# A change to a kernel

A Trainium2 kernel in raw Bass. Each change is traced through the code before it is run; then its result is given, and at the end why.

## The inputs

From the reference program:

~~~python
kernel_name = 'mk_dlrm_tower_d1_rec_r8_135d03'
~~~

The reference program's inputs, by name, type and shape:

~~~text
dense_ctx: float32 [1024, 16]
ids: int32 [1024, 50]
tbl_0: float32 [1000, 300]
tbl_1: float32 [12500, 300]
tbl_2: float32 [1000, 300]
tbl_3: float32 [1000, 300]
tbl_4: float32 [1250, 300]
tbl_5: float32 [12500, 300]
tbl_6: float32 [1250, 300]
tbl_7: float32 [1000, 300]
tbl_8: float32 [1250, 300]
tbl_9: float32 [12500, 300]
tbl_10: float32 [1000, 300]
tbl_11: float32 [12500, 300]
tbl_12: float32 [1250, 300]
tbl_13: float32 [1250, 300]
tbl_14: float32 [1250, 300]
tbl_15: float32 [1250, 300]
tbl_16: float32 [1000, 300]
tbl_17: float32 [1000, 300]
tbl_18: float32 [12500, 300]
tbl_19: float32 [1000, 300]
tbl_20: float32 [1000, 300]
tbl_21: float32 [1000, 300]
tbl_22: float32 [1250, 300]
tbl_23: float32 [1000, 300]
tbl_24: float32 [1000, 300]
tbl_25: float32 [1000, 300]
tbl_26: float32 [1250, 300]
tbl_27: float32 [1000, 300]
tbl_28: float32 [12500, 300]
tbl_29: float32 [1000, 300]
tbl_30: float32 [1000, 300]
tbl_31: float32 [1250, 300]
tbl_32: float32 [1000, 300]
tbl_33: float32 [1000, 300]
tbl_34: float32 [1000, 300]
tbl_35: float32 [1250, 300]
tbl_36: float32 [1250, 300]
tbl_37: float32 [1250, 300]
tbl_38: float32 [1000, 300]
tbl_39: float32 [1250, 300]
tbl_40: float32 [1000, 300]
tbl_41: float32 [1250, 300]
tbl_42: float32 [1250, 300]
tbl_43: float32 [1250, 300]
tbl_44: float32 [1000, 300]
tbl_45: float32 [1000, 300]
tbl_46: float32 [1250, 300]
tbl_47: float32 [1250, 300]
tbl_48: float32 [1250, 300]
tbl_49: float32 [1250, 300]
r_label_embedding: float32 [1024, 200, 300]
W_top1: float32 [216, 512]
b_top1: float32 [512]
W_top2: float32 [512, 256]
b_top2: float32 [256]
W_top3: float32 [256, 1]
L0_rec_w1: float32 [300, 8]
L0_rec_b1: float32 [8]
L0_rec_w2: float32 [8, 1]
L0_rec_w3: float32 [300, 8]
L0_rec_b3: float32 [8]
L0_rec_w4: float32 [8, 1]
L0_rec_w5: float32 [600, 300]
L0_rec_b5: float32 [300]
L0_rec_w6: float32 [300, 300]
L0_rec_b6: float32 [300]
L0_rec_w7: float32 [44850, 300]
L0_rec_b7: float32 [300]
L0_rec_w8: float32 [600, 300]
L0_rec_b8: float32 [300]
L0_rec_v: float32 [300, 4]
~~~

## The kernel

This version passes the check below. Parts that the changes do not touch are left out, as marked.

~~~python
from contextlib import ExitStack
import numpy as np
import concourse.bass as bass
from concourse import mybir
F32 = mybir.dt.float32
I32 = mybir.dt.int32
ALU = mybir.AluOpType
ACT = mybir.ActivationFunctionType
AX_X = mybir.AxisListType.X
P = 128
BATCH, FIELDS, EMB, LABELS, RANK, HIDDEN = 1024, 50, 300, 200, 4, 8
CTX, TOP1, TOP2 = 16, 512, 256
TILES = BATCH // P
PAD = float(-2 ** 32 + 1)
DISTANCES = EMB // 2
FINE = 5
COARSE = DISTANCES // FINE
THIRD = P // 3
LEFT = EMB - 2 * P - THIRD
PARTS = [(0, COARSE, 0), (3, 5, 0), (1, COARSE, 0), (2, 1, 0), (3, 5, 5)]
PART_AT = [0, 30, 35, 65, 66]
PHASE_ROWS = [P, P, COARSE * LEFT, 3 * THIRD]
UNITS = sum(n for _, n, _ in PARTS)
CHUNKS = UNITS * FINE
STAGGER = PART_AT[2]
STARTS = [UNITS * (t // 2) + STAGGER * (t % 2) for t in range(TILES)]
ENDS = [at + UNITS for at in STARTS]
TOTAL = ENDS[-1]
RING = 3
PLACES = 3
HH = 448
FG = 10
NFG = FIELDS // FG
HALF = FG
HALVES = 2 * NFG
SLAB = 8
SLABS = LABELS // SLAB
SLOTS = 3
X_SLOTS = FIELDS // SLAB
END_SLOTS = X_SLOTS + SLOTS
OUT8 = 3
DIAGS = 5
JUNK = 4
LAB_FIELDS = SLOTS * SLAB
QC, QCN = 120, 2 * EMB // 120
EC, ECN = 100, EMB // 100
ZW = LABELS + CTX
ZC, ZCN = ZW // 2, 2
M1, M2 = TOP1 // P, TOP2 // P
CONSTS = 16
FILLS = (FINE + 1) // 2
CHAIN = 8
HEAD_ABS = FG
def active(u):
    return sorted((t for t in range(TILES) if STARTS[t] <= u < ENDS[t]), key=lambda t: t % 2)
def part_of(u):
    return sum(u % UNITS >= at for at in PART_AT) - 1
def part_count(u):
    return u // UNITS * len(PARTS) + part_of(u)
def phase_of(u):
    phase, _, first = PARTS[part_of(u)]
    return phase, u % UNITS - PART_AT[part_of(u)] + first
def rows_of(u):
    return PHASE_ROWS[phase_of(u)[0]]
def begins_part(u):
    return u % UNITS in PART_AT
def slots_of(u):
    slots = [t % 2 for t in active(u)]
    return slots[0], len(slots)
def hh_at(t):
    return t % 2 * 2 + t // 2 % 2
def gathers(t):
    return 16 * FG * (t // 2 + 1)
def wsums_before(t):
    return t * 2 * FIELDS - (FIELDS if t else 0)
COST = {"dots": 39, "wsums": 46, "slab": 32, "mask": 15, "normalise": 10, "pooled": 10}
CROSS, UNIT, GATHER, LOAD_W7, LOAD_SLAB = (0, 7, 14), (0, 28, 55), 145, 20, 33
FIRST_CROSS, GATHERED = 120, -350
def pool_items(t):
    return ([("dots", t, h) for h in range(HALVES)] + [("mask", t, 0), ("normalise", t, 0)]
            + [("wsums", t, h) for h in range(HALVES)] + [("pooled", t, 0)])
def plan():
    before, items, tail = [], [[] for _ in range(TOTAL)], []
    pool_ticks, loads = {}, [(0, "w7", u) for u in range(RING)]
    pool = [item for t in range(1, TILES) for item in pool_items(t)]
    slabs = [("slab", t, s) for t in range(TILES) for s in range(SLABS)]
    now = c = npool = abs_tick = mask_at = normalise_at = 0
    begun, ended = {}, {-1: FIRST_CROSS, -2: 0, -3: 0}
    landed, weighed, slab_end, slab_ready, switch = {}, {}, [], {}, None
    gather_end = GATHERED
    for t, j in [(1, j) for j in range(NFG)] + [(2, 0), (2, 1)]:
        gather_end += 125
        landed[t, j] = gather_end + 20
    def slot_free(n):
        if switch is not None and n >= switch:
            if n < switch + X_SLOTS:
                return weighed[TILES - 1, HALVES - 1]
            return slab_end[n - END_SLOTS]
        return slab_end[n - SLOTS] if n >= SLOTS else weighed.get((1, HALVES - 1), 1e9)
    while c < TOTAL or len(slab_end) < len(slabs):
        u, nslab, due, held = c - 1, len(slab_end), 1e9, False
        if c < TOTAL:
            due = FIRST_CROSS if c < 2 else begun[c - 2] + 0.45 * UNIT[len(active(c - 2))]
            held = npool < len(pool) and c > STARTS[pool[npool][1]] - 8
            if now >= due and not held:
                now = max(now, ended[c - RING]) + CROSS[len(active(c))]
                begun[c] = max(ended[c - 1], now + 15)
                ended[c] = begun[c] + UNIT[len(active(c))]
                if c + RING < TOTAL:
                    loads.append((ended[c], "w7", c + RING))
                c += 1
                continue
        here = before if c == 0 else items[u] if c < TOTAL else tail
        item, at = None, 1e9
        if npool < len(pool):
            item = kind, t, h = pool[npool]
            at = landed.get((t, h // 2), 1e9) if kind == "dots" else 0
            if (kind == "mask" and u < mask_at or kind == "normalise" and u < normalise_at
                    or kind == "pooled" and t > 1 and u < STARTS[t - 1] - 4):
                at = due
        slab, slab_at = None, 1e9
        if nslab < len(slabs):
            slab = slabs[nslab]
            if nslab not in slab_ready and slot_free(nslab) < 1e9:
                free = slot_free(nslab)
                loads.append((free, "slab", nslab))
                slab_ready[nslab] = max(free + 45, slab_ready.get(nslab - 1, 0) + LOAD_SLAB
                                        + LOAD_W7 * (c < TOTAL))
            slab_at = slab_ready.get(nslab, 1e9)
            if c < TOTAL and u < ENDS[slab[1]] + 4:
                slab_at = max(slab_at, due)
        wanted = max(0, (u - UNITS - 4) * 172 // (TOTAL - UNITS - 7))
        urgent = False
        if item:
            left = sum(COST[kind] for kind, t, _ in pool[npool:] if t == item[1])
            urgent = held or left > (STARTS[item[1]] - 9 - u) * (UNIT[2] - CROSS[2]) * 0.8
        if item and at <= now and (urgent or nslab >= wanted or slab_at > now):
            pass
        elif slab and slab_at <= now and (nslab < wanted + 4 or c == TOTAL):
            item = slab
        elif not (item and at <= now):
            now = min(when for when in (1e9 if held else due, at, slab_at) if when > now)
            continue
        here.append(item)
        kind, t, h = item
        now += COST[kind]
        if kind == "slab":
            slab_end.append(now)
            continue
        npool += 1
        assert u <= STARTS[t] - 8, (item, u)
        if kind == "dots" and h % 2 == 0:
            for n in range(h // 2 * FG, (h // 2 + 1) * FG):
                if t > 1 or n >= HEAD_ABS:
                    abs_tick = max(abs_tick + 1, (u + 1) * FINE)
                    pool_ticks[abs_tick] = [("abs", t, n)]
        if kind == "dots" and h == HALVES - 1:
            pool_ticks.setdefault((u + 1) * FINE + 1, []).append(("exp_scores", t, 0))
            mask_at = max(u + 1, abs_tick // FINE + 1)
        if kind == "mask":
            pool_ticks.setdefault((u + 1) * FINE, []).append(("exp_softmax", t, 0))
            normalise_at = u + 2
        if kind == "wsums":
            weighed[t, h] = now
            if h % 2 and t + 1 < TILES and (t + 1, h // 2) not in landed:
                gather_end = max(gather_end, now) + GATHER
                landed[t + 1, h // 2] = gather_end + 25
        if kind == "pooled" and t == TILES - 1:
            switch = (nslab + 2 * SLOTS - 1) // SLOTS * SLOTS
    loads.sort(key=lambda load: load[0])
    return before, items, tail, pool_ticks, [load[1:] for load in loads], switch
BEFORE, ITEMS, TAIL, POOL_TICKS, LOADS, SWITCH = plan()
LABELLED = {item[1]: u for u in range(TOTAL) for item in ITEMS[u] if item[::2] == ("slab", SLABS - 1)}
ROWS_OF = {"dots": HALF, "slab": SLAB}
ROWS_BEFORE, _rows = {}, JUNK
for _item in [("dots", 0, h) for h in range(HALVES)] + BEFORE + [i for u in ITEMS for i in u] + TAIL:
    ROWS_BEFORE[_item] = _rows
    _rows += ROWS_OF.get(_item[0], 0)
def slab_slot(n):
    if n < SWITCH:
        return n % SLOTS, n // SLOTS + 1
    turn, slot = divmod(n - SWITCH + SLOTS, END_SLOTS)
    return slot, turn + (SWITCH // SLOTS if slot < SLOTS else 1)
def schedule():
    at = {}
    for u in range(1, TOTAL):
        if begins_part(u):
            first = u - (9 if phase_of(u)[0] == 2 else 5)
            for n in range(FILLS):
                at[(first + n) * FINE + 2] = ("fill", u, n)
    for t in range(TILES):
        if t:
            at[(STARTS[t] - 7) * FINE + 2] = ("qt", t, 0)
            at[(STARTS[t] - 6) * FINE + 2] = ("h", t, 0)
        if ENDS[t] < TOTAL:
            at[ENDS[t] * FINE + 4] = ("f7t", t, 0)
            at[ENDS[t] * FINE + 8] = ("out8", t, 0)
    late = []
    tops = ("zt", "h1", "h2", "y")
    for t in range(TILES):
        tick = (LABELLED.get(t, TOTAL) + 1) * FINE + 2
        taken = sorted(at)
        while any(tick - 4 < k < tick + 19 for k in taken):
            tick += 1
        if tick + 16 > TOTAL * FINE:
            late.append(t)
            continue
        for n, name in enumerate(tops):
            at[tick + 4 * n] = (name, t, 0)
    end = [("f7t", TILES - 1, 0), ("out8", TILES - 1, 0)] + [(name, t, 0) for t in late for name in tops]
    copies = {}
    for tick, (name, of, n) in sorted(at.items()):
        if name == "f7t":
            copies.setdefault(tick - 2, []).append(("f7s", of, 0))
        if name == "fill" and phase_of(of)[0] >= 2:
            copies.setdefault(tick - 2, []).append(("dup", of, n))
        copies.setdefault(tick + (2 if name == "fill" else 3), []).append((name, of, n))
    return at, end, copies
BURSTS, END_BURSTS, COPIES = schedule()
def dlrm_tower(nc, ids, tables, labels, ctx_in, w_score, b_rep, w5, b5, w6, b67_in, w7, w8, b8,
               v_i, v_j, top1, bias1, top2, bias2, top3, ident_in, y_out):
    with ExitStack() as ctx:
        def sb(name, shape, dt=F32):
            return ctx.enter_context(nc.sbuf_tensor(name, shape, dt))
        def ps(name, shape):
            return ctx.enter_context(nc.psum_tensor(name, shape, F32))
        def sem(name):
            return ctx.enter_context(nc.semaphore(name))
# ... lines 229 to 233 left out
        bias1_sb = sb("bias1_sb", [P, M1])
        top2_sb = sb("top2_sb", [P, M1, TOP2])
        bias2_sb = sb("bias2_sb", [P, M2])
        top3_sb = sb("top3_sb", [P, M2])
        pads = sb("pads", [P, FIELDS])
        g_all = sb("g_all", [P, CHUNKS])
        score_u = sb("score_u", [P, 2, EMB + 1])
        narrow = sb("narrow", [1, 3 * EMB + 2 * P])
        b5_sb = narrow[:, 0:EMB]
        bias8 = narrow[:, EMB:2 * EMB]
        b8_sb = narrow[:, 2 * EMB:3 * EMB]
        ones = narrow[:, 3 * EMB:3 * EMB + P]
        y_sb = narrow[:, 3 * EMB + P:3 * EMB + 2 * P]
        ids_sb = sb("ids_sb", [P, TILES, FIELDS], I32)
        x = sb("x", [P, FIELDS, EMB])
        absum = sb("absum", [P, FIELDS])
        columns = sb("columns", [P, 4, 2])
        top, ntop, exsum, rsum = (columns[:, i, :] for i in range(4))
        abs_junk = sb("abs_junk", [P, 2, EMB], mybir.dt.bfloat16)
        score = sb("score", [P, 2, FIELDS])
        empty = sb("empty", [P, FIELDS], I32)
        ex = sb("ex", [P, 2, FIELDS])
        qa = sb("qa", [P, 2, 2, EMB])
        q = sb("q", [P, 2 * EMB])
        hh = sb("hh", [P, 4, HH])
        fine = sb("fine", [P, PLACES, FINE, 2 * P])
        dup = sb("dup", [P, 2, 2, P])
        picked = sb("picked", [P, RING, 2, P])
        prod = sb("prod", [P, RING, FINE, 2 * P])
        w7_sb = sb("w7_sb", [P, RING, FINE * EMB])
        out8 = sb("out8", [P, OUT8, EMB])
        big = sb("big", [P, 2 * ECN * P])
        small = sb("small", [P, EMB])
        qt = big[0:QC, 0:QCN * P]
        f7t, ht = (big[0:EC, n * ECN * P:(n + 1) * ECN * P] for n in range(2))
# ... lines 269 to 275 left out
        lab_flat = lab[:].rearrange("p k e -> p (k e)")
        at = [0]
        def early(rows, *dims):
            n = int(np.prod(dims))
            at[0] += n
            view = lab_flat[0:rows, LAB_FIELDS * EMB - at[0]:LAB_FIELDS * EMB - at[0] + n]
            return view.rearrange("p (a b) -> p a b", a=dims[0]) if len(dims) == 2 else view
        score_w = early(HIDDEN, 2, EMB + 1)
        score_v = early(HIDDEN, 2, P)
# ... lines 285 to 287 left out
        junk = sb("junk", [P, JUNK, EMB])
        z = sb("z", [P, TILES, ZW])
        acc = ps("acc", [P, 3, 512])
        coarse = ps("coarse", [P, 2, 512])
# ... lines 292 to 297 left out
        ids_loaded = sem("ids_loaded")
        gathered = [[sem(f"gathered{parity}_{j}") for j in range(NFG)] for parity in range(2)]
        abs_done = sem("abs_done")
        rows_done = sem("rows_done")
        exp1_done = sem("exp1_done")
        chain = sem("chain")
        ntop_ready = sem("ntop_ready")
        exp2_done = sem("exp2_done")
        wsum_done = sem("wsum_done")
        diag_ready = sem("diag_ready")
        diag_used = sem("diag_used")
        halves_added = sem("halves_added")
        q_ready = sem("q_ready")
# ... lines 311 to 325 left out
        def row_of(t, n):
            return lab[:, n, :] if t == 1 and n < LAB_FIELDS else x[:, n, :]
        def slab_place(slot):
            if slot < SLOTS:
                return lab[:, slot * SLAB:(slot + 1) * SLAB, :]
            return x[:, (slot - SLOTS) * SLAB:(slot - SLOTS + 1) * SLAB, :]
        def hh_cols(u, start, *tail):
            tiles = active(u)
            cols = hh[:, bass.ds(hh_at(tiles[0]), 1), bass.ds(start, 1)]
            step = hh_at(tiles[-1]) - hh_at(tiles[0])
            return bass.AP(tensor=cols.tensor, offset=cols.offset,
                           ap=[list(cols.ap[0]), [max(step, 1) * HH, len(tiles)]]
                           + [list(dim) for dim in tail])
        HEAD_BURSTS = [("qt", 0, 0), ("h", 0, 0)] + [("fill", 0, n) for n in range(FILLS)]
        steps_in_order = HEAD_BURSTS + [BURSTS[tick] for tick in sorted(BURSTS)] + END_BURSTS
        Q_TURNED = {t: 3 + steps_in_order.index(("qt", t, 0)) for t in range(TILES)}
        class Steps:
            def __init__(self):
                self.pe = self.copied = self.fine = self.out8 = 0
            def copy(self, name, u, n):
                if name == "fill":
                    self.fine += 1
                elif name == "out8":
                    self.out8 += 1
                elif name == "dup":
                    self.copied += len(range(2 * n, min(2 * n + 2, FINE)))
                else:
                    self.copied += {"f7s": 1, "qt": 2, "h": 2, "f7t": 2, "zt": 1, "h1": M1, "h2": M2,
                                    "y": 1}[name]
        block = ctx.enter_context(nc.Block())
        @block.sync
        def _(sp):
# ... lines 358 to 361 left out
            for dst, src in ((ident[:], ident_in), (w5_sb[:], w5), (b5_sb, b5), (w6t, w6), (b67, b67_in),
# ... lines 363 to 366 left out
                sp.dma_start(dst, src).then_inc(consts, 16)
            for kind, n in LOADS:
                if kind == "w7":
                    if n >= RING:
                        sp.wait_ge(unit_used, n - RING + 1)
                    sp.dma_start(w7_sb[:, n % RING, :], w7[n % UNITS]).then_inc(w7_loaded[n % RING], 16)
                    continue
                slot, _ = slab_slot(n)
                t, s = divmod(n, SLABS)
                if n < SLOTS:
                    sp.wait_ge(wsum_done, wsums_before(1) + 2 * SLAB * (n + 1))
                elif SWITCH <= n < SWITCH + X_SLOTS:
                    sp.wait_ge(wsum_done, wsums_before(TILES))
                else:
                    held = n - SLOTS if n < SWITCH else n - END_SLOTS
                    sp.wait_ge(rows_done, ROWS_BEFORE["slab", held // SLABS, held % SLABS] + SLAB)
                sp.dma_start(slab_place(slot).rearrange("p k e -> p (k e)"),
                             label_rows[t, :, s * SLAB * EMB:(s + 1) * SLAB * EMB]
                             ).then_inc(slab_loaded[slot], 16)
        @block.gpsimd
        def _(pool):
            pool.dma_start(ids_sb[:], ids.rearrange("(t p) n -> p t n", p=P)).then_inc(ids_loaded, 16)
            pool.wait_ge(ids_loaded, 16)
            def gather(t, n):
                pool.indirect_dma_start(
                    out=row_of(t, n), out_offset=None, in_=tables[n],
                    in_offset=bass.IndirectOffsetOnAxis(ap=ids_sb[:, t, n:n + 1], axis=0)
                ).then_inc(gathered[t % 2][n // FG], 16)
            for n in range(FIELDS):
                gather(0, n)
            pool.wait_ge(copied, ECN + 2)
            for n in range(LAB_FIELDS):
                gather(1, n)
            for n in range(LAB_FIELDS, FIELDS):
                if n == LAB_FIELDS or n % FG == 0:
                    used = (n // FG + 1) * FG
                    pool.wait_ge(wsum_done, used)
                    pool.wait_ge(diag_used, used)
                gather(1, n)
            pool.wait_ge(wsum_done, FIELDS)
            pool.wait_ge(diag_used, FIELDS)
            for t in range(2, TILES):
                for n in range(FIELDS):
                    if t > 2 and n % FG == 0 or t == 2 and n >= LAB_FIELDS and (n == LAB_FIELDS or n % FG == 0):
                        pool.wait_ge(wsum_done, wsums_before(t - 1) + 2 * FG * (n // FG + 1))
                    gather(t, n)
            for t in (TILES - 2, TILES - 1):
                for j in range(NFG):
                    pool.wait_ge(gathered[t % 2][j], gathers(t))
        @block.vector
        def _(dve):
            dve.memset(ones, 1.0).then_inc(filled, 1)
            dve.memset(pads[:], PAD).then_inc(filled, 1)
            for r in range(JUNK):
                dve.memset(junk[:, r, :], 0.0).then_inc(rows_done, 1)
            dve.wait_ge(consts, 16 * CONSTS)
            dve.tensor_tensor(v_rows[:, 0, :], v_rows[:, 0, :], v_rows[:, 1, :],
                              ALU.mult).then_inc(g_ready, 1)
            dve.wait_ge(g_ready, 1)
            dve.tensor_reduce(g_all[:], v_rows[:, 0, :].rearrange("p (n r) -> p n r", r=RANK),
                              AX_X, ALU.add).then_inc(g_ready, 1)
            dve.wait_ge(g_ready, 2)
            dve.wait_ge(filled, 2)
            dve.wait_ge(copied, 1)
            def row(count, in0, in1, out):
                dve.wait_ge(rows_done, count - JUNK + 1)
                dve.scalar_tensor_tensor(junk[:, count % JUNK, :], in0, 1.0, in1, ALU.mult, ALU.mult,
                                         accum_out=out).then_inc(rows_done, 1)
            def dots(t, half):
                if half % 2 == 0:
                    dve.wait_ge(gathered[t % 2][half // 2], gathers(t))
                for i in range(HALF):
                    n, head = (half * HALF + i) // 2, i % 2
                    row(ROWS_BEFORE["dots", t, half] + i, row_of(t, n), score_u[:, head, 0:EMB],
                        score[:, head, n:n + 1])
            def then(t, k):
                dve.wait_ge(chain, t * CHAIN + k)
            def mask(t):
                dve.wait_ge(abs_done, FIELDS * (t + 1))
                dve.tensor_scalar(empty[:], absum[:], 0.0, None, ALU.is_equal).then_inc(chain, 1)
                dve.wait_ge(exp1_done, 2 * (t + 1))
                then(t, 1)
                dve.memset(rsum, 0.0).then_inc(chain, 1)
                for head in range(2):
                    dve.copy_predicated(score[:, head, :], empty[:], pads[:]).then_inc(chain, 1)
                then(t, 4)
                dve.tensor_reduce(top, score[:], AX_X, ALU.max).then_inc(chain, 1)
                then(t, 5)
                dve.tensor_scalar(ntop, top, -1.0, None, ALU.mult).then_inc(ntop_ready, 1)
            def normalise(t):
                dve.wait_ge(exp2_done, 2 * (t + 1))
                dve.reciprocal(rsum, exsum).then_inc(chain, 1)
                then(t, 6)
                for head in range(2):
                    dve.tensor_scalar(ex[:, head, :], ex[:, head, :], rsum[:, head:head + 1], None,
                                      ALU.mult).then_inc(chain, 1)
                then(t, 8)
            def weigh(t, k, n, head, part):
                if k < 4:
                    dve.tensor_scalar(part, row_of(t, n), ex[:, head, n:n + 1], None,
                                      ALU.mult).then_inc(wsum_done, 1)
                else:
                    dve.wait_ge(wsum_done, wsums_before(t) + k - 3)
                    dve.scalar_tensor_tensor(part, row_of(t, n), ex[:, head, n:n + 1], part,
                                             ALU.mult, ALU.add).then_inc(wsum_done, 1)
            def wsums(t, half):
                for k in range(half * HALF, (half + 1) * HALF):
                    weigh(t, k, k // 2, k % 2, qa[:, k // 2 % 2, k % 2, :])
            def pooled(t):
                dve.wait_ge(wsum_done, wsums_before(t + 1))
                dve.wait_ge(pe_step, Q_TURNED[t - 1])
                dve.tensor_tensor(q[:].rearrange("p (h e) -> p h e", h=2), qa[:, 0], qa[:, 1],
                                  ALU.add).then_inc(q_ready, 1)
                dve.wait_ge(q_ready, t + 1)
            def wsums_even():
                for k in range(FIELDS):
                    weigh(0, k, k // 2 * 2, k % 2, qa[:, k // 2 % 2, k % 2, :])
            def pooled_with():
                dve.wait_ge(wsum_done, FIELDS)
                dve.tensor_tensor(qa[:, 0], qa[:, 0], qa[:, 1], ALU.add).then_inc(halves_added, 1)
                dve.wait_ge(halves_added, 1)
                dve.wait_ge(diag_used, FIELDS)
                dve.tensor_tensor(q[:].rearrange("p (h e) -> p h e", h=2),
                                  qa[:, 0], heads[:, :, 0:EMB], ALU.add).then_inc(q_ready, 1)
                dve.wait_ge(q_ready, 1)
            def cross(u):
# ... lines 493 to 502 left out
                dve.tensor_tensor(prod[0:rows, u % RING, :, slot * P:(slot + n) * P],
                                  fine[0:rows, part_count(u) % PLACES, :, slot * P:(slot + n) * P],
                                  window, ALU.mult).then_inc(cross_ready, 1)
            def slab(t, s):
                if s == 0:
                    dve.wait_ge(out8_ready, t + 1)
                slot, loads = slab_slot(t * SLABS + s)
                dve.wait_ge(slab_loaded[slot], 16 * loads)
                for k in range(SLAB):
                    row(ROWS_BEFORE["slab", t, s] + k, slab_place(slot)[:, k, :], out8[:, t % OUT8, :],
                        z[:, t, s * SLAB + k:s * SLAB + k + 1])
            def take(items):
                for kind, t, n in items:
                    if kind == "dots":
                        dots(t, n)
                    elif kind == "mask":
                        mask(t)
                    elif kind == "normalise":
                        normalise(t)
                    elif kind == "wsums":
                        wsums(t, n)
                    elif kind == "pooled":
                        pooled(t)
                    elif kind == "slab":
                        slab(t, n)
# ... lines 528 to 539 left out
        def _(pe):
            steps = Steps()
            def done(ins):
                ins.then_inc(pe_step, 1)
                steps.pe += 1
            def after_copies():
                pe.wait_ge(copied, steps.copied)
                if steps.fine:
                    pe.wait_ge(fine_ready, steps.fine)
                if steps.out8:
                    pe.wait_ge(out8_ready, steps.out8)
            def turn_coarse(u):
                pe.wait_ge(picked_ready, u + 1)
                if u >= 2:
                    pe.wait_ge(cross_ready, u - 1)
                rows = rows_of(u)
                for t in active(u):
                    last = pe.transpose(coarse[0:rows, u % 2, t % 2 * P:(t % 2 + 1) * P],
                                        picked[:, u % RING, t % 2, 0:rows], ident[:])
                last.then_inc(coarse_ready, 1)
            def turn_fine(u, n):
                phase, _ = phase_of(u)
                rows = PHASE_ROWS[phase]
                for m in range(2 * n, min(2 * n + 2, FINE)):
                    for t in active(u):
                        dst = misc[0:rows, (m % 2 * 2 + t % 2) * P:(m % 2 * 2 + t % 2 + 1) * P]
                        if phase < 2:
                            start = (EMB, P)[phase] - m
                            last = pe.transpose(dst, hh[:, hh_at(t), start:start + P], ident[:])
                        else:
                            last = pe.transpose(dst, dup[:, m % 2, t % 2, 0:rows], ident[:])
                done(last)
            def scratch(t):
                return acc[:, t % 3, :]
            def turn_q(t):
                pe.wait_ge(q_ready, t + 1)
                for c in range(QCN):
                    dst = scratch(t)[0:QC, c * P:(c + 1) * P] if c < 4 else misc[0:QC, 0:P]
                    last = pe.transpose(dst, q[:, c * QC:(c + 1) * QC], ident[:])
                done(last)
            def make_h(t):
                dst = scratch(t)[:, 0:EMB]
                for c in range(QCN):
                    pe.matmul(dst, qt[:, c * P:(c + 1) * P], w5_sb[:, c, :], start=c == 0, stop=False)
                done(pe.matmul(dst, ones, b5_sb, start=False, stop=True))
            def turn_f7(t):
                for c in range(ECN):
                    pe.transpose(scratch(t)[0:EC, c * P:(c + 1) * P], f7s[:, c * EC:(c + 1) * EC], ident[:])
                for c in range(ECN):
                    last = pe.transpose(misc[0:EC, c * P:(c + 1) * P],
                                        hh[:, hh_at(t), c * EC:(c + 1) * EC], ident[:])
                done(last)
            def make_out8(t):
                dst = scratch(t)[:, 0:EMB]
                for c in range(ECN):
                    pe.matmul(dst, ht[:, c * P:(c + 1) * P], w68[:, c, :], start=c == 0, stop=False)
                    pe.matmul(dst, f7t[:, c * P:(c + 1) * P], w8_sb[:, c, :], start=False, stop=False)
                done(pe.matmul(dst, ones, bias8, start=False, stop=True))
            def turn_z(t):
                pe.wait_ge(rows_done, ROWS_BEFORE["slab", t, SLABS - 1] + SLAB)
                for c in range(ZCN):
                    last = pe.transpose(misc[0:ZC, c * P:(c + 1) * P], z[:, t, c * ZC:(c + 1) * ZC], ident[:])
                done(last)
            def make_h1(bank):
                for m in range(M1):
                    for c in range(ZCN):
                        last = pe.matmul(acc[:, bank, m * P:(m + 1) * P], top1_sb[:, c, m * P:(m + 1) * P],
                                         zt[:, c * P:(c + 1) * P], start=c == 0, stop=c == ZCN - 1)
                done(last)
            def make_h2():
                for m in range(M2):
                    for c in range(M1):
                        last = pe.matmul(misc[:, m * P:(m + 1) * P], top2_sb[:, c, m * P:(m + 1) * P],
                                         h1t[:, c * P:(c + 1) * P], start=c == 0, stop=c == M1 - 1)
                done(last)
            def make_y():
                for c in range(M2):
                    last = pe.matmul(misc[0:1, 0:P], top3_sb[:, c:c + 1], h2t[:, c * P:(c + 1) * P],
                                     start=c == 0, stop=c == M2 - 1)
                done(last)
# ... lines 620 to 662 left out
            for k in range(FIELDS):
                n, head = k // 2 * 2 + 1, k % 2
                pe.wait_ge(diag_ready, k + 1)
                pe.matmul(heads[:, head, 0:EMB], diag[:, k % DIAGS, :], x[:, n, :],
                          start=k < 2, stop=k >= FIELDS - 2).then_inc(diag_used, 1)
            for name, of, n in HEAD_BURSTS:
                burst(name, of, n, 0)
# ... lines 670 to 692 left out
        def _(act):
            steps = Steps()
            def turned():
                steps.pe += 1
                act.wait_ge(pe_step, steps.pe)
            def copy(out, in_, func=ACT.Copy, **kw):
                act.activation(out, in_, func, **kw).then_inc(copied, 1)
            def pick_window(u):
                phase, k = phase_of(u)
# ... lines 702 to 705 left out
                else:
                    start, windows, width = ((2 * P + THIRD, COARSE, LEFT), (2 * P, 3, THIRD))[phase - 2]
                    cols = hh_cols(u, start + windows * FINE * k + 1, [FINE, windows], [1, width])
                    out = out[:, :, 0:windows * width].rearrange("p t (k n) -> p t k n", k=windows)
                if u >= RING:
                    act.wait_ge(coarse_ready, u - RING + 1)
                act.activation(out, cols, ACT.Copy).then_inc(picked_ready, 1)
            def repeat_fine(u, n):
                phase, _ = phase_of(u)
                slot, tiles = slots_of(u)
                start, width = ((2 * P + THIRD, LEFT), (2 * P, THIRD))[phase - 2]
                times = PHASE_ROWS[phase] // width
                for m in range(2 * n, min(2 * n + 2, FINE)):
                    cols = hh_cols(u, start - m, [0, times], [1, width])
                    copy(dup[:, m % 2, slot:slot + tiles, 0:times * width].rearrange(
                        "p t (k n) -> p t k n", k=times), cols)
            def copy_fine(u, n):
                rows = rows_of(u)
                slot, tiles = slots_of(u)
                ms = range(2 * n, min(2 * n + 2, FINE))
                made = misc[0:rows, 0:len(ms) * 2 * P].rearrange("p (m b) -> p m b", b=2 * P)
                act.activation(fine[0:rows, part_count(u) % PLACES, ms[0]:ms[-1] + 1,
                                    slot * P:(slot + tiles) * P],
                               made[:, :, slot * P:(slot + tiles) * P], ACT.Copy).then_inc(fine_ready, 1)
            def respond(name, of, n, bank):
                made = steps.copied
                if name == "f7s":
                    act.wait_ge(unit_used, ENDS[of])
                    copy(f7s, acc[:, of % 3, 0:EMB])
                elif name == "dup":
                    repeat_fine(of, n)
                else:
                    turned()
                if name == "fill":
# ... lines 740 to 743 left out
                elif name == "h":
                    copy(hh[:, hh_at(of), 0:EMB], acc[:, of % 3, 0:EMB])
                    copy(hh[:, hh_at(of), EMB:HH], acc[:, of % 3, 0:HH - EMB])
                    act.wait_ge(copied, made + 2)
                elif name == "f7t":
                    copy(f7t, acc[0:EC, of % 3, 0:ECN * P])
                    copy(ht, misc[0:EC, 0:ECN * P])
                elif name == "out8":
                    if of >= OUT8:
                        act.wait_ge(rows_done, ROWS_BEFORE["slab", of - OUT8, SLABS - 1] + SLAB)
                    act.activation(out8[:, of % OUT8, :], acc[:, of % 3, 0:EMB],
                                   ACT.Copy).then_inc(out8_ready, 1)
                elif name == "zt":
# ... lines 757 to 763 left out
                        copy(h2t[:, m * P:(m + 1) * P], misc[:, m * P:(m + 1) * P], ACT.Relu,
                             bias=bias2_sb[:, m:m + 1])
                elif name == "y":
                    if of:
                        act.wait_ge(y_stored, 16 * of)
                    copy(y_sb, misc[0:1, 0:P])
                    act.wait_ge(copied, made + 1)
                    act.dma_start(y_out[of * P:(of + 1) * P, :].rearrange("b o -> o b"),
                                  y_sb).then_inc(y_stored, 16)
                steps.copy(name, of, n)
            def sum_abs(t, n):
                act.wait_ge(gathered[t % 2][n // FG], gathers(t))
                if FIELDS * t + n >= 2:
                    act.wait_ge(abs_done, FIELDS * t + n - 1)
                act.activation(abs_junk[:, n % 2, :], row_of(t, n), ACT.Abs,
                               accum_out=absum[:, n:n + 1]).then_inc(abs_done, 1)
            def exp_scores(t):
                act.wait_ge(rows_done, ROWS_BEFORE["dots", t, HALVES - 1] + HALF)
                for head in range(2):
                    act.activation(score[:, head, :], score[:, head, :], ACT.Exp,
                                   bias=score_u[:, head, EMB:EMB + 1]).then_inc(exp1_done, 1)
            def exp_softmax(t):
                act.wait_ge(ntop_ready, t + 1)
                for head in range(2):
                    act.activation(ex[:, head, :], score[:, head, :], ACT.Exp,
                                   bias=ntop[:, head:head + 1],
                                   accum_out=exsum[:, head:head + 1]).then_inc(exp2_done, 1)
            def make_diags():
                act.wait_ge(chain, CHAIN)
                for k in range(FIELDS):
                    n, head = k // 2 * 2 + 1, k % 2
                    if k >= DIAGS:
                        act.wait_ge(diag_used, k - DIAGS + 1)
                    act.activation(diag[:, k % DIAGS, :], ident[:], ACT.Copy,
                                   scale=ex[:, head, n:n + 1]).then_inc(diag_ready, 1)
            turned()
            copy(score_u[:], heads[:, :, 0:EMB + 1])
            act.wait_ge(consts, 16 * CONSTS)
            turned()
            for m in range(ECN):
                copy(w68[:, m, :], acc[0:EC, m, 0:EMB])
            copy(bias8, misc[0:1, 0:EMB])
            steps.copied += ECN + 2
            for n in range(FIELDS):
                sum_abs(0, n)
            exp_scores(0)
            exp_softmax(0)
            make_diags()
            for n in range(HEAD_ABS // 2):
                sum_abs(1, n)
            for name, of, n in HEAD_BURSTS:
                respond(name, of, n, 0)
                if name == "qt":
                    for n in range(HEAD_ABS // 2, HEAD_ABS):
                        sum_abs(1, n)
                if name == "h":
                    for u in range(RING):
                        pick_window(u)
            act.wait_ge(g_ready, 2)
            for u in range(TOTAL):
                rows = rows_of(u)
                slot, n = slots_of(u)
                act.wait_ge(cross_ready, u + 1)
                for m in range(FINE):
                    chunk = prod[0:rows, u % RING, m, slot * P:(slot + n) * P]
                    pair = u % UNITS * FINE + m
                    act.activation(chunk, chunk, ACT.Copy,
                                   scale=g_all[0:rows, pair:pair + 1]).then_inc(chunk_ready, 1)
                    if m == 1 and u + RING < TOTAL:
                        pick_window(u + RING)
                    tick = u * FINE + m
                    for name, of, i in COPIES.get(tick, ()):
                        respond(name, of, i, (max(t for t in range(TILES) if STARTS[t] <= u) + 1) % 3)
                    for name, t, i in POOL_TICKS.get(tick, ()):
                        if name == "abs":
                            sum_abs(t, i)
                        elif name == "exp_scores":
                            exp_scores(t)
                        elif name == "exp_softmax":
                            exp_softmax(t)
            respond("f7s", TILES - 1, 0, 0)
            for name, of, n in END_BURSTS:
                respond(name, of, n, TILES % 3)
            act.wait_ge(y_stored, 16 * TILES)
def pair_order():
    u, m, p = np.meshgrid(np.arange(UNITS), np.arange(FINE), np.arange(P), indexing="ij")
    phase, k0 = (np.array([phase_of(unit)[n] for unit in range(UNITS)])[u] for n in range(2))
    k = np.choose(phase, [k0, k0, p // LEFT, 3 * k0 + p // THIRD])
    d = FINE * k + m + 1
    i = (np.choose(phase, [p, P + p, 2 * P + THIRD + p % LEFT, 2 * P + p % THIRD]) - m) % EMB
    j = (i + d) % EMB
    lo, hi = np.minimum(i, j), np.maximum(i, j)
    once = (p < np.choose(phase, PHASE_ROWS)) & ~((d == DISTANCES) & (i >= DISTANCES))
    return lo, hi, once
_OUT = ((BATCH, 1), "float32")
def kernel(**inputs):
# ... lines 860 to 867 left out
    def pair_rows(idx):
        out = np.zeros((UNITS, FINE, P, RANK), np.float32)
        out[once] = a["L0_rec_v"][idx[once]]
        return out.transpose(2, 0, 1, 3).reshape(P, -1)
    def split(w, rows):
        return w.reshape(-1, rows, w.shape[-1]).transpose(1, 0, 2)
    def columns(b, rows):
        return b.reshape(-1, rows).T
# ... lines 876 to 896 left out
    for name, array in arrays.items():
        array = np.ascontiguousarray(array)
        sent[f"in_{name}"] = array
        aps[name] = nc.dram_tensor(f"in_{name}", array.shape, mybir.dt.from_np(array.dtype),
                                   kind="ExternalInput").ap()
    shape, dtype = _OUT
    y = nc.dram_tensor("out_y", shape, mybir.dt.from_np(np.dtype(dtype)), kind="ExternalOutput").ap()
# ... lines 904 to 910 left out
~~~

## The check

Each version is built for the chip and then run in the instruction-level simulator with its race detector on. The run must end, and the outputs must be finite and agree with the reference within bounds. A version can fail by a data race, a semaphore race, a deadlock, NaN or inf, wrong values, a read of memory that it has not written, or a refusal by the build. The simulator fills memory that was never written with NaN and refuses most reads of bytes that still belong to an earlier tile.

## Change 1, to the kernel above

~~~diff
--- before.py
+++ after.py
@@ -17,22 +17,22 @@
 COARSE = DISTANCES // FINE
 THIRD = P // 3
 LEFT = EMB - 2 * P - THIRD
-PARTS = [(0, COARSE, 0), (3, 5, 0), (1, COARSE, 0), (2, 1, 0), (3, 5, 5)]
-PART_AT = [0, 30, 35, 65, 66]
+PARTS = [(0, COARSE), (2, 1), (3, COARSE // 3), (1, COARSE)]
+PART_AT = [0, 30, 31, 41]
 PHASE_ROWS = [P, P, COARSE * LEFT, 3 * THIRD]
-UNITS = sum(n for _, n, _ in PARTS)
+UNITS = sum(n for _, n in PARTS)
 CHUNKS = UNITS * FINE
-STAGGER = PART_AT[2]
+STAGGER = PART_AT[3]
 STARTS = [UNITS * (t // 2) + STAGGER * (t % 2) for t in range(TILES)]
 ENDS = [at + UNITS for at in STARTS]
 TOTAL = ENDS[-1]
 RING = 3
 PLACES = 3
 HH = 448
-FG = 10
+FG = 5
 NFG = FIELDS // FG
-HALF = FG
-HALVES = 2 * NFG
+HALF = 2 * FG
+HALVES = NFG
 SLAB = 8
 SLABS = LABELS // SLAB
 SLOTS = 3
@@ -50,7 +50,7 @@
 CONSTS = 16
 FILLS = (FINE + 1) // 2
 CHAIN = 8
-HEAD_ABS = FG
+HEAD_ABS = 2 * FG
 def active(u):
     return sorted((t for t in range(TILES) if STARTS[t] <= u < ENDS[t]), key=lambda t: t % 2)
 def part_of(u):
@@ -58,8 +58,7 @@
 def part_count(u):
     return u // UNITS * len(PARTS) + part_of(u)
 def phase_of(u):
-    phase, _, first = PARTS[part_of(u)]
-    return phase, u % UNITS - PART_AT[part_of(u)] + first
+    return PARTS[part_of(u)][0], u % UNITS - PART_AT[part_of(u)]
 def rows_of(u):
     return PHASE_ROWS[phase_of(u)[0]]
 def begins_part(u):
@@ -73,23 +72,23 @@
     return 16 * FG * (t // 2 + 1)
 def wsums_before(t):
     return t * 2 * FIELDS - (FIELDS if t else 0)
-COST = {"dots": 39, "wsums": 46, "slab": 32, "mask": 15, "normalise": 10, "pooled": 10}
-CROSS, UNIT, GATHER, LOAD_W7, LOAD_SLAB = (0, 7, 14), (0, 28, 55), 145, 20, 33
-FIRST_CROSS, GATHERED = 120, -350
-def pool_items(t):
-    return ([("dots", t, h) for h in range(HALVES)] + [("mask", t, 0), ("normalise", t, 0)]
-            + [("wsums", t, h) for h in range(HALVES)] + [("pooled", t, 0)])
+COST = {"dots": 40, "wsums": 45, "slab": 32, "mask": 15, "normalise": 8, "pooled": 9}
+CROSS, UNIT, GATHER, LOAD_W7, LOAD_SLAB = (0, 8, 14), (0, 29, 57), 70, 20, 33
+FIRST_CROSS, GATHERED, FIRST_GATHER, PACE = 85, -410, 63, 75
 def plan():
     before, items, tail = [], [[] for _ in range(TOTAL)], []
     pool_ticks, loads = {}, [(0, "w7", u) for u in range(RING)]
-    pool = [item for t in range(1, TILES) for item in pool_items(t)]
+    dots = [("dots", t, h) for t in range(1, TILES) for h in range(HALVES)]
+    rest = [item for t in range(1, TILES) for item in
+            [("mask", t, 0), ("normalise", t, 0)] + [("wsums", t, h) for h in range(HALVES)] + [("pooled", t, 0)]]
     slabs = [("slab", t, s) for t in range(TILES) for s in range(SLABS)]
-    now = c = npool = abs_tick = mask_at = normalise_at = 0
+    now = c = abs_tick = normalise_at = 0
+    mask_at = {}
     begun, ended = {}, {-1: FIRST_CROSS, -2: 0, -3: 0}
     landed, weighed, slab_end, slab_ready, switch = {}, {}, [], {}, None
     gather_end = GATHERED
-    for t, j in [(1, j) for j in range(NFG)] + [(2, 0), (2, 1)]:
-        gather_end += 125
+    for t, j in [(1, j) for j in range(NFG)] + [(2, j) for j in range(LAB_FIELDS // FG)]:
+        gather_end += FIRST_GATHER
         landed[t, j] = gather_end + 20
     def slot_free(n):
         if switch is not None and n >= switch:
@@ -101,7 +100,7 @@
         u, nslab, due, held = c - 1, len(slab_end), 1e9, False
         if c < TOTAL:
             due = FIRST_CROSS if c < 2 else begun[c - 2] + 0.45 * UNIT[len(active(c - 2))]
-            held = npool < len(pool) and c > STARTS[pool[npool][1]] - 8
+            held = bool(rest) and c > STARTS[rest[0][1]] - 8
             if now >= due and not held:
                 now = max(now, ended[c - RING]) + CROSS[len(active(c))]
                 begun[c] = max(ended[c - 1], now + 15)
@@ -112,12 +111,16 @@
                 continue
         here = before if c == 0 else items[u] if c < TOTAL else tail
         item, at = None, 1e9
-        if npool < len(pool):
-            item = kind, t, h = pool[npool]
-            at = landed.get((t, h // 2), 1e9) if kind == "dots" else 0
-            if (kind == "mask" and u < mask_at or kind == "normalise" and u < normalise_at
+        if rest:
+            item, at = rest[0], 0
+            kind, t, h = item
+            if (kind == "mask" and u < mask_at.get(t, 1e9) or kind == "normalise" and u < normalise_at
                     or kind == "pooled" and t > 1 and u < STARTS[t - 1] - 4):
                 at = due
+        if dots and dots[0][1] <= rest[0][1] + 1:
+            when = landed.get(dots[0][1:], 1e9)
+            if dots[0][1] == rest[0][1] or at > now and when <= now:
+                item, at = dots[0], when
         slab, slab_at = None, 1e9
         if nslab < len(slabs):
             slab = slabs[nslab]
@@ -129,11 +132,11 @@
             slab_at = slab_ready.get(nslab, 1e9)
             if c < TOTAL and u < ENDS[slab[1]] + 4:
                 slab_at = max(slab_at, due)
-        wanted = max(0, (u - UNITS - 4) * 172 // (TOTAL - UNITS - 7))
+        wanted = max(0, (u - UNITS - 4) * PACE // 100)
         urgent = False
         if item:
-            left = sum(COST[kind] for kind, t, _ in pool[npool:] if t == item[1])
-            urgent = held or left > (STARTS[item[1]] - 9 - u) * (UNIT[2] - CROSS[2]) * 0.8
+            left = sum(COST[kind] for kind, t, _ in dots + rest if t == rest[0][1])
+            urgent = held or left > (STARTS[rest[0][1]] - 9 - u) * (UNIT[2] - CROSS[2]) * 0.8
         if item and at <= now and (urgent or nslab >= wanted or slab_at > now):
             pass
         elif slab and slab_at <= now and (nslab < wanted + 4 or c == TOTAL):
@@ -147,24 +150,26 @@
         if kind == "slab":
             slab_end.append(now)
             continue
-        npool += 1
-        assert u <= STARTS[t] - 8, (item, u)
-        if kind == "dots" and h % 2 == 0:
-            for n in range(h // 2 * FG, (h // 2 + 1) * FG):
+        if kind == "dots":
+            dots.pop(0)
+            for n in range(h * FG, (h + 1) * FG):
                 if t > 1 or n >= HEAD_ABS:
                     abs_tick = max(abs_tick + 1, (u + 1) * FINE)
-                    pool_ticks[abs_tick] = [("abs", t, n)]
-        if kind == "dots" and h == HALVES - 1:
-            pool_ticks.setdefault((u + 1) * FINE + 1, []).append(("exp_scores", t, 0))
-            mask_at = max(u + 1, abs_tick // FINE + 1)
+                    pool_ticks.setdefault(abs_tick, []).append(("abs", t, n))
+            if h == HALVES - 1:
+                pool_ticks.setdefault((u + 1) * FINE + 1, []).append(("exp_scores", t, 0))
+                mask_at[t] = max(u + 1, abs_tick // FINE + 1)
+            continue
+        rest.pop(0)
+        assert u <= STARTS[t] - 8, (item, u)
         if kind == "mask":
             pool_ticks.setdefault((u + 1) * FINE, []).append(("exp_softmax", t, 0))
             normalise_at = u + 2
         if kind == "wsums":
             weighed[t, h] = now
-            if h % 2 and t + 1 < TILES and (t + 1, h // 2) not in landed:
+            if t + 1 < TILES and (t + 1, h) not in landed:
                 gather_end = max(gather_end, now) + GATHER
-                landed[t + 1, h // 2] = gather_end + 25
+                landed[t + 1, h] = gather_end + 25
         if kind == "pooled" and t == TILES - 1:
             switch = (nslab + 2 * SLOTS - 1) // SLOTS * SLOTS
     loads.sort(key=lambda load: load[0])
@@ -246,11 +251,11 @@
         y_sb = narrow[:, 3 * EMB + P:3 * EMB + 2 * P]
         ids_sb = sb("ids_sb", [P, TILES, FIELDS], I32)
         x = sb("x", [P, FIELDS, EMB])
-        absum = sb("absum", [P, FIELDS])
+        absum = sb("absum", [P, 2, FIELDS])
         columns = sb("columns", [P, 4, 2])
         top, ntop, exsum, rsum = (columns[:, i, :] for i in range(4))
         abs_junk = sb("abs_junk", [P, 2, EMB], mybir.dt.bfloat16)
-        score = sb("score", [P, 2, FIELDS])
+        score = sb("score", [P, 2, 2, FIELDS])
         empty = sb("empty", [P, FIELDS], I32)
         ex = sb("ex", [P, 2, FIELDS])
         qa = sb("qa", [P, 2, 2, EMB])
@@ -400,8 +405,8 @@
             for n in range(LAB_FIELDS, FIELDS):
                 if n == LAB_FIELDS or n % FG == 0:
                     used = (n // FG + 1) * FG
-                    pool.wait_ge(wsum_done, used)
-                    pool.wait_ge(diag_used, used)
+                    pool.wait_ge(wsum_done, (used + 1) // 2 * 2)
+                    pool.wait_ge(diag_used, used // 2 * 2)
                 gather(1, n)
             pool.wait_ge(wsum_done, FIELDS)
             pool.wait_ge(diag_used, FIELDS)
@@ -433,24 +438,23 @@
                 dve.scalar_tensor_tensor(junk[:, count % JUNK, :], in0, 1.0, in1, ALU.mult, ALU.mult,
                                          accum_out=out).then_inc(rows_done, 1)
             def dots(t, half):
-                if half % 2 == 0:
-                    dve.wait_ge(gathered[t % 2][half // 2], gathers(t))
+                dve.wait_ge(gathered[t % 2][half], gathers(t))
                 for i in range(HALF):
                     n, head = (half * HALF + i) // 2, i % 2
                     row(ROWS_BEFORE["dots", t, half] + i, row_of(t, n), score_u[:, head, 0:EMB],
-                        score[:, head, n:n + 1])
+                        score[:, t % 2, head, n:n + 1])
             def then(t, k):
                 dve.wait_ge(chain, t * CHAIN + k)
             def mask(t):
                 dve.wait_ge(abs_done, FIELDS * (t + 1))
-                dve.tensor_scalar(empty[:], absum[:], 0.0, None, ALU.is_equal).then_inc(chain, 1)
+                dve.tensor_scalar(empty[:], absum[:, t % 2, :], 0.0, None, ALU.is_equal).then_inc(chain, 1)
                 dve.wait_ge(exp1_done, 2 * (t + 1))
                 then(t, 1)
                 dve.memset(rsum, 0.0).then_inc(chain, 1)
                 for head in range(2):
-                    dve.copy_predicated(score[:, head, :], empty[:], pads[:]).then_inc(chain, 1)
+                    dve.copy_predicated(score[:, t % 2, head, :], empty[:], pads[:]).then_inc(chain, 1)
                 then(t, 4)
-                dve.tensor_reduce(top, score[:], AX_X, ALU.max).then_inc(chain, 1)
+                dve.tensor_reduce(top, score[:, t % 2], AX_X, ALU.max).then_inc(chain, 1)
                 then(t, 5)
                 dve.tensor_scalar(ntop, top, -1.0, None, ALU.mult).then_inc(ntop_ready, 1)
             def normalise(t):
@@ -776,16 +780,16 @@
                 if FIELDS * t + n >= 2:
                     act.wait_ge(abs_done, FIELDS * t + n - 1)
                 act.activation(abs_junk[:, n % 2, :], row_of(t, n), ACT.Abs,
-                               accum_out=absum[:, n:n + 1]).then_inc(abs_done, 1)
+                               accum_out=absum[:, t % 2, n:n + 1]).then_inc(abs_done, 1)
             def exp_scores(t):
                 act.wait_ge(rows_done, ROWS_BEFORE["dots", t, HALVES - 1] + HALF)
                 for head in range(2):
-                    act.activation(score[:, head, :], score[:, head, :], ACT.Exp,
+                    act.activation(score[:, t % 2, head, :], score[:, t % 2, head, :], ACT.Exp,
                                    bias=score_u[:, head, EMB:EMB + 1]).then_inc(exp1_done, 1)
             def exp_softmax(t):
                 act.wait_ge(ntop_ready, t + 1)
                 for head in range(2):
-                    act.activation(ex[:, head, :], score[:, head, :], ACT.Exp,
+                    act.activation(ex[:, head, :], score[:, t % 2, head, :], ACT.Exp,
                                    bias=ntop[:, head:head + 1],
                                    accum_out=exsum[:, head:head + 1]).then_inc(exp2_done, 1)
             def make_diags():
~~~

### Trace

1. Hunks in order.
 - Constants: `PARTS` becomes four pairs, phases 0, 2, 3, 1 at 0, 30, 31, 41. `STAGGER` is `PART_AT[3]`. `FG` is 5, `NFG` 10, `HALF` 10, `HALVES` 10; `HEAD_ABS` stays 10.
 - `phase_of` loses its `first` term.
 - `plan`: new costs; `pool` is split into `dots` and `rest`; `mask_at` is per tile; abs ticks use `setdefault`.
 - Allocation: `absum` becomes [P,2,50], `score` [P,2,2,50].
 - Pool queue: rounded waits on `wsum_done` and `diag_used`.
 - Vector: `dots` waits per item on `gathered`; `mask` uses parity views.
 - Scalar: `sum_abs`, `exp_scores`, `exp_softmax` use parity views.

2. Geometry. 30 + 1 + 10 + 30 = 71 units, as before. `LEFT` is 300 − 256 − 42 = 2, and phase 2 has 60 rows. Phase 3 now runs k = 0..9 in one part, formerly 0..4 and 5..9. The last window column is 256 + 15·9 + 1 + 4 (m adds nothing here) with windows at 5 apart: 392 + 10 + 41 = 443, below `HH` 448. `pair_order` reads `phase_of` too, so w7 and g rows are permuted the same way.

3. Tiles. STARTS are 0, 41, 71, 112, 142, 183, 213, 254 and TOTAL is 325. A tile starts at unit offset 0 or 41, both in `PART_AT`, so `active` never changes inside a part. `hh_cols` sees tiles (0,1) at 41 and (1,2) at 71, sorted even first, so its step stays positive.

4. Does a fill overwrite a live `fine` place? The place is `part_count(u) % PLACES`, four parts per round, three places. The fill for u=30 (place 1) is at units 21–23, for u=31 (place 2) at 26–28, for u=41 (place 0) at 36–38, when part 0 ended at 30. For u=71 (place 1) it is at 66–68; the earlier owner was unit 30. For u=102 (place 0) it is at 97–99; the earlier owner ended at 70. The scalar queue has passed `act.wait_ge(cross_ready, u + 1)` by then, so every old reader is complete. The wait for the filled data sits in left-out lines of cross.

5. Do bursts collide? qt and h for a start at 41 are at units 34 and 35, fills 36–38; for 71 they are 64, 65, 66–68, and f7t/out8 at ticks 359 and 363. All keys are distinct. For t=3 start 112: 105, 106, 107–109, then f7t of tile 1 at tick 564. The gap 547 to 564 is 17 ticks, too short for a top burst, so the spare bank cannot change in the middle of one. Bank t%3: tile 3 begins at unit 105, tile 0 finished near 73; tile 4 at 135, tile 1 near 114.

6. Gather counts. A group holds five fields, so `gathers(t)` = 80·(t//2+1). `dots(t, half)` covers n = 5·half to 5·half+4, matching group `half`. For tile 1 at n=24, `used`=25. Row 24 is read by k=24,25 of `wsums_even`, needing 26, and the wait is 26. At n=30, `used`=35: row 34 needs 36 (wait 36), row 33 needs 34 (wait 34). At n=45 both waits are 50. The odd group size is handled.

7. Tile 2 group 4 holds rows 20–24. Rows 20–23 need tile 0 only. Row 24 waits 50 + 2·5·5 = 100, the count after tile 1's fields 0–24. The preset landings cover only 24//5 = 4 groups, so group 4 is planned after `weighed[1,4]`. For t>2, the wait at group j is `wsums_before(t-1)` + 10(j+1), exactly its five rows.

8. Can a later gather meet an earlier wait on the same semaphore? Tile t+2 increments the tile-t semaphore. Past the early rows it first waits for weights of t+1, which follow mask(t+1) and all abs of t+1. Early rows of tile 2 wait for `wsum_done` 50, after mask(0) waited `abs_done` 50. Every tile-t waiter has passed.

9. Dots of t+1 now run among rest(t). Is `score` still being read? Parity (t+1)%2 was last read by exp_softmax(t−1). `dots[0][1] <= rest[0][1] + 1` lets t+1 begin only after pooled(t−1), hence after normalise(t−1) waited `exp2_done` at 2t. That closes it. `absum` of that parity was last read in mask(t−1); the scalar queue waited `ntop_ready` t in exp_softmax(t−1), at an earlier tick. `then(t,5)` puts the absum read before that increment.

10. `ex`, `top`, `ntop`, `exsum` and `rsum` remain single. They are touched only by rest items, kept in tile order; pooled(t) waits all `wsum_done` before mask(t+1) can release exp_softmax(t+1). exp_scores(t+1) needs the last dots of t+1, which land only after the last wsums(t), so `exp1_done` counts stay in order. `chain` still counts 8 per tile.

11. Deadlock by order? abs ticks for dots placed in unit u begin at (u+1)·5, after cross(u+1), thus after those dots on the vector queue. `abs_tick` is monotone, so `abs_done` order is kept. `mask_at` is `abs_tick // FINE + 1`, one unit after the last abs. Could `held` force a premature item? Per tile the chain is about 700 of gather plus 285 of mask and normalise plus 450 of wsums, near 1450, against 30 units of 57 = 1710. pooled(t) may run from STARTS[t−1] − 4, leaving 67 units for the following tile. The assertion's slack looks positive, though the plan cannot be run in full by hand.

12. out8 reuse: out8(3) at 183 needs tile 0's 25 slabs, while `wanted` is (183−75)·75//100 = 81. At 284, out8(6) needs 100 and wanted is 156. Slabs wait for u ≥ ENDS + 4, two units after the out8 copy.

13. Row counts come from `ROWS_BEFORE`, built from the same item lists, so junk and exp waits agree. Score slices are [P,1], [P,50], [P,2,50], all legal. Space grows by 200 + 400 = 600 bytes; several allocations are left out, so the total cannot be formed. Semaphores grow by ten.

14. Weighing. No printed line gives a fault. The riskiest new access is the early dots write into `score[:, t % 2]`, closed by the `exp2_done` wait in `normalise` two tiles back. The remaining risk is the plan's assertion or a held item, and space. A pass is forecast.

Verdict before the run: it passes the check (chance of passing: 77 in 100).

### Result

The version passed the check. It also gave the right result on a Trainium2 chip.

## Why change 1 passed

A near version deadlocked:

~~~text
DeadlockException: Deadlock detected!
simulate(): machine quiescent with 33 timeline(s) still parked — deadlock:
  core 0 I-10522: parked on SemWait { wait: SyncWait { sync_type: semaphore, id: 143, ant_name: Some("chunk_ready"), wait_mode: sem_ge_imm, wait_value: Some(81), wait_reg: None }, receive_overhead_ns: 29 }
  core 0 I-106: parked on SemWait { wait: SyncWait { sync_type: semaphore, id: 144, ant_name: Some("unit_used"), wait_mode: sem_ge_imm, wait_value: Some(17), wait_reg: None }, receive_overhead_ns: 0 }
[cut]
~~~

From that version to this one:

~~~diff
--- before.py
+++ after.py
@@ -156,5 +156,5 @@
                 if t > 1 or n >= HEAD_ABS:
                     abs_tick = max(abs_tick + 1, (u + 1) * FINE)
-                    pool_ticks[abs_tick] = [("abs", t, n)]
+                    pool_ticks.setdefault(abs_tick, []).append(("abs", t, n))
             if h == HALVES - 1:
                 pool_ticks.setdefault((u + 1) * FINE + 1, []).append(("exp_scores", t, 0))
~~~

The riskiest place is the plan's `pool_ticks` dictionary. `mask(t)` files `("exp_softmax", t, 0)` under tick `(u + 1) * FINE`. While `normalise` waits for `normalise_at = u + 2`, the change lets dots of the next tile run early if their rows have landed. Their first abs takes `max(abs_tick + 1, (u + 1) * FINE)`, which can be that same tick.

`pool_ticks.setdefault(abs_tick, []).append(("abs", t, n))` keeps both entries. The near version's `pool_ticks[abs_tick] = [("abs", t, n)]` replaces the list, so the Scalar engine never issues that exponential and `dve.wait_ge(exp2_done, 2 * (t + 1))` cannot be met.

The message fits: `chunk_ready` at 81 is the first chunk of unit 16, after 16 units of 5, and `unit_used` at 17 is the w7 load for unit 19. Vector likely stopped in `normalise(1)`, since only tile 2 has rows landed so early; the printed part does not name that wait.

The old kernel used the plain assignment safely because one ordered `pool` list put dots of t+1 after `pooled(t)`. The deciding rule comes from the code: every planned semaphore producer must survive into the emitted stream.

The trace in hindsight. The forecast was right, but the line that the near version shows to be decisive was never tested. Step 1 noted "abs ticks use `setdefault`", and step 11 checked only that ticks are monotone, not whether two kinds of entry share a tick. Steps 9 and 10 soundly closed buffer reuse. Step 2 is false in "256 + 15·9 + 1 + 4": the base is 256 + 135 + 1 = 392, without the 4; its end, 443, is right. Step 11's slack was an estimate, and step 4 left the data wait to unseen lines of cross. The pass settles the doubts about the plan's assertion and space.

To carry over. When a change lets a planner interleave items that were strictly ordered, check every write to a shared schedule slot for one that replaces an entry some engine waits on.
